# A change to a kernel

A Trainium2 kernel in raw Bass. Each change is traced through the code before it is run; then its result is given, and at the end why.

## The inputs

From the reference program:

~~~python
kernel_name = 'mk_decoder_preln_d1_seqx_r4_23ee3c'
~~~

The reference program's inputs, by name, type and shape:

~~~text
x: float32 [4, 512, 512]
ctx_512: float32 [4, 512, 128]
L0_attn_weight_qkv: float32 [3072, 512]
L0_attn_weight_proj: float32 [512, 2048]
L0_ffn_gate_w: float32 [8, 512]
L0_ffn_w1: float32 [8, 352, 512]
L0_ffn_w2: float32 [8, 352, 512]
L0_ffn_w3: float32 [8, 512, 352]
L0_ffn_sw1: float32 [704, 512]
L0_ffn_sw2: float32 [704, 512]
L0_ffn_sw3: float32 [512, 704]
~~~

## The kernel

This version passes the check below. Parts that the changes do not touch are left out, as marked.

~~~python
from collections import namedtuple
from contextlib import ExitStack
import concourse.bass as bass
from concourse import mybir
P = 128
ALU = mybir.AluOpType
ACT = mybir.ActivationFunctionType
AX_X = mybir.AxisListType.X
F32 = mybir.dt.float32
F32R = mybir.dt.float32r
BF16 = mybir.dt.bfloat16
BATCH, SEQ, HID = 4, 512, 512
TOK_TILES = SEQ // P
TILES = BATCH * TOK_TILES
KC = HID // P
# ... lines 16 to 27 left out
for batch, steps in ((2, [(0, s) for s in (0, 2, 4, 6, 8, 10, 11, 12, 13, 14, 15)]),
                     (3, [(1, s) for s in (0, 1, 6, 8, 9, 10, 11, 12, 13, 14)] + [(2, 1)])):
    tiles = [batch * TOK_TILES + t for t in range(TOK_TILES)]
    for at, ops in zip(steps, [[("stats", tiles[0])], [("stats", tiles[1])], [("stats", tiles[2])],
                               [("stats", tiles[3]), ("gather", batch)], [("norm", batch)],
                               [("stage", tiles[0])], [("stage", tiles[1])], [("xt", tiles[0]), ("stage", tiles[2])],
                               [("xt", tiles[1]), ("stage", tiles[3])], [("xt", tiles[2])], [("xt", tiles[3])]]):
# ... lines 35 to 54 left out
S_FIRST = 30
# ... lines 56 to 58 left out
for at, us in ((6, (0, 1)), (7, (2, 3)), (8, (4, 5)), (10, (10, 11)), (11, (12, 13)), (12, (14, 15)), (18, (24, 25)),
               (19, (26, 27)), (20, (28, 29))):
    START_END[3, at] = [("first_s", u) for u in us]
for at, us in ((9, (6, 7)), (13, (16, 17)), (17, (20, 21))):
# ... lines 63 to 65 left out
def attention_steps(first, last):
    ops = []
    for b in range(BATCH):
        plan = side_work(b, first, last)
        for s in range(UNITS + (5 if b == BATCH - 1 and last else 0)):
# ... lines 71 to 78 left out
            ops += [("out", int(c[1]), b if s > UNITS else b - 1) for c in plan.get(s, []) if c[0] == "y"]
            ops += LATE_TILES.get((b, s), []) if first else []
            ops += START_CHAINS.get((b, s), []) if last else []
            if s <= UNITS + 1 and done % TOK_TILES == 0 and (done >= TOK_TILES or not first):
                ops.append(("pv", done // TOK_TILES - 1))
            if s <= UNITS and (done >= 0 or not first):
                ops.append(("turn", done))
            ops += START_END.get((b, s), []) if last else []
    return ops
# ... lines 88 to 131 left out
def moments(eng, count, src, st, first, n, s_var):
    for t in range(n):
        tile_moments(eng, count, src, st, first, t)
    gather_moments(eng, count, st, first, n, s_var)
def tile_moments(eng, count, src, st, first, t):
    count.mark(eng.bn_stats(st["stats"][:, first + t, :], src[:, t, :]))
def gather_moments(eng, count, st, first, n, s_var):
    tiles = slice(first, first + n)
    eng.wait_ge(count.sem, count.start + count.n)
    count.mark(eng.memset(st["nt"][:, tiles], 0.0))
    for t in range(first, first + n):
        ready = count.mark(eng.bn_aggr(st["mv"][:, t, :], st["stats"][:, t, :]))
    eng.wait_ge(count.sem, ready)
    eng.tensor_scalar(st["ve"][:, tiles], st["mv"][:, tiles, 1], EPS, None, ALU.add).then_inc(s_var, 1)
def roots(eng, count, st, first, n, s_pow, pow_value):
    tiles = slice(first, first + n)
# ... lines 148 to 153 left out
KV, XG, XD = 8, 4, 16
# ... lines 155 to 158 left out
ITEMS = BATCH * KV
S_UNITS = XG * TOK_TILES
VW = 32
def turns_in(m, k):
    if k == 2 and m + 1 < ITEMS:
        return [("m", m + 1)]
    if k == 4 and m % 2 == 0 and m + 4 < ITEMS:
        return [("q", m // 2 + 2)]
    if k == 4 and m % KV == 1 and m + KV < ITEMS:
        return [("k", m // KV + 1)]
# ... lines 169 to 174 stand in the diff
        at = S_FIRST + S_UNITS * m + 2 * k
        units = [("s", n) for n in (at, at + 1) if n < S_UNITS * ITEMS]
        ops += units[0:1]
        if m < ITEMS:
            ops += [("st", 2 * k + 1), ("st", 2 * k)]
        ops += units[1:]
# ... lines 181 to 186 stand in the diff
def taken(kind, n):
    return sum(what != "o" for what, _ in X_TURNS[:X_TURNS.index((kind, n)) + 1])
def score_of(u):
# ... lines 190 to 194 left out
EXPERTS, WIDE, SHARED = 8, 352, 704
# ... lines 196 to 201 left out
TOP = 2
N_ROUTED = (TOP * BATCH * SEQ - EXPERTS) // P + EXPERTS
N_SMALL = EXPERTS + 1
N_BIG = (N_ROUTED - N_SMALL) // 2
assert 2 * N_BIG + N_SMALL == N_ROUTED
N_SLOT = N_BIG + N_SMALL
BIG = 2 * P
SORTED = N_ROUTED * P
THRESHOLDS = BATCH * SEQ // BIG
WC = 3
ROWS_LAST = WIDE - 2 * P
TAIL_TILES = 5
HEAD_TILES = TILES - TAIL_TILES
N_Y = HEAD_TILES + N_ROUTED + TAIL_TILES
RING = 3
Y_RING = 4
SMALL_AT = [(2 * i + 1) * N_SLOT // (2 * N_SMALL) for i in range(N_SMALL)]
BIG_AT = [s for s in range(N_SLOT) if s not in SMALL_AT]
# ... lines 220 to 227 stand in the diff
        for _ in range(2 if COLUMN[s] < N_BIG else 1):
            steps.append(Step(x, 2 + s, x, True, True))
            x += 1
    for t in range(TAIL_TILES):
        steps += [Step(x + t, 2 + N_SLOT + n, x + t, n == 0, n == 1) for n in range(2)]
    return steps
# ... lines 234 to 236 left out
LOAD_FIRST = [min(i for i, s in enumerate(FFN) if s.load == n) for n in range(N_LOAD)]
# ... lines 238 to 240 left out
TAIL_AT = X_FIRST[HEAD_TILES + N_ROUTED]
def routed(n):
    return n - HEAD_TILES if HEAD_TILES <= n < HEAD_TILES + N_ROUTED else None
def tile_of(n):
    return n if n < HEAD_TILES else n - N_ROUTED
def tiles_of(s):
# ... lines 247 to 259 stand in the diff
PICK_STEP = LAST_LOGITS + 1
RANK_STEP = PICK_STEP + 2
def mixed_tile(n):
    return n // 4 * 2 + n % 2, n // 2 % 2
def mixed_before(i):
    plan = {4: 4, 5: 8, 6: 13, 7: 18, 8: 23, 9: 28}
    return plan.get(i - TAIL_AT, 0) if i < N_FFN else TOP * TILES
def build(nc, x, ctx_in, w_qkv_t, w_proj_t, gate_t, w1_t, w2_t, w3_t, kinds, out):
# ... lines 268 to 271 left out
    gate_v = gate_t.rearrange("(c p) e -> p c e", p=P)
# ... lines 273 to 275 left out
    with ExitStack() as whole:
        def sem(name):
            return whole.enter_context(nc.semaphore(name))
        def keep(name, shape, dt=F32):
            return whole.enter_context(nc.sbuf_tensor(name, shape, dt))
# ... lines 281 to 283 left out
        norm = {n: keep(n, [P, TILES] + w) for n, w in (("stats", [6]), ("mv", [2]), ("ve", []), ("rstd", []),
                                                        ("nt", []))}
        mv, rstd = norm["mv"], norm["rstd"]
# ... lines 287 to 291 left out
        s_var = sem("s_var")
# ... lines 293 to 323 left out
        s_qt = sem("s_qt")
# ... lines 325 to 335 left out
        s_xmax = sem("s_xmax")
# ... lines 337 to 341 left out
        s_od = sem("s_od")
        s_to = sem("s_to")
        s_xs = sem("s_xs")
        s_st = sem("s_st")
        s_xe = sem("s_xe")
        s_xpv = sem("s_xpv")
        s_oe = sem("s_oe")
        s_gw = sem("s_gw")
        s_fn = sem("s_fn")
# ... lines 351 to 359 left out
        s_blank = sem("s_blank")
# ... lines 361 to 367 left out
        s_wd = [[sem(f"s_w{k}{n}") for n in range(RING)] for k in (1, 2, 3)]
        s_a1, s_a2, s_a3 = (sem(f"s_a{n}") for n in (1, 2, 3))
# ... lines 370 to 377 left out
        s_y = sem("s_y")
        s_ya = sem("s_ya")
        s_yd = sem("s_yd")
# ... lines 381 to 387 stand in the diff
        pa = ExitStack()
        def sba(name, shape, dt=F32):
            return pa.enter_context(nc.sbuf_tensor(name, shape, dt))
        xh = sba("xh", [P, KC, BATCH * SEQ], F32R)
        with ExitStack() as come:
            staged = come.enter_context(nc.sbuf_tensor("staged", [P, KC, BATCH * SEQ], F32))
        xl = sba("xl", [P, KC, BATCH * SEQ], F32R)
# ... lines 395 to 401 left out
        qh = sba("qh", [P, QPG, SEQ], F32R)
        ql = sba("ql", [P, QPG, SEQ], F32R)
        kh = sba("kh", [P, 2, SEQ], F32R)
        kl = sba("kl", [P, 2, SEQ], F32R)
        v_t = sba("v_t", [P, SEQ])
# ... lines 407 to 412 left out
        ah = sba("ah", [P, QPG, SEQ], F32R)
        al = sba("al", [P, QPG, SEQ], F32R)
        mask = sba("mask", [P, SEQ])
# ... lines 416 to 420 left out
        def sbb(name, shape, dt=F32):
            return pb.enter_context(nc.sbuf_tensor(name, shape, dt))
        xn = sbb("xn", [P, TOK_TILES, HID])
        ctx_s = sbb("ctx_s", [P, TOK_TILES, KV * XD])
        ctx_p = sbb("ctx_p", [P, TOK_TILES, KV * XD])
        vx = sbb("vx", [P, 2, KV, TOK_TILES, VW])
        k_raw = sbb("k_raw", [P, SEQ])
        k_hi = sbb("k_hi", [P, SEQ])
        k_lo = sbb("k_lo", [P, SEQ])
        q_raw = sbb("q_raw", [P, SEQ])
        q_hi = sbb("q_hi", [P, SEQ])
        q_lo = sbb("q_lo", [P, SEQ])
# ... lines 433 to 435 left out
        k3 = sbb("k3", [P, KV, SEQ])
        q3 = sbb("q3", [P, 4, 2, SEQ])
        o_t = sbb("o_t", [P, 2, SEQ])
        xp = sbb("xp", [P, 2, XG, TOK_TILES, SEQ])
# ... lines 440 to 443 left out
        def sbc(name, shape, dt=F32):
            return pc.enter_context(nc.sbuf_tensor(name, shape, dt))
        def block_of_weights(n):
            w12h, w3h = sbc(f"w12h{n}", [P, KC, 2, WIDE], F32R), sbc(f"w3h{n}", [P, WC, HID], F32R)
            with ExitStack() as come:
                w12_raw = come.enter_context(nc.sbuf_tensor(f"w12_raw{n}", [P, KC, 2, WIDE], F32))
                w3_raw = come.enter_context(nc.sbuf_tensor(f"w3_raw{n}", [P, WC, HID], F32))
            w12l, w3l = sbc(f"w12l{n}", [P, KC, 2, WIDE], F32R), sbc(f"w3l{n}", [P, WC, HID], F32R)
            return w12_raw, w3_raw, w12h, w12l, w3h, w3l
        pd = ExitStack()
        fn_all = pd.enter_context(nc.sbuf_tensor("fn_all", [P, TILES, HID], F32))
        pd.close()
        weights_2 = block_of_weights(2)
# ... lines 457 to 491 left out
        back = sbc("back", [P, N_SMALL])
        rev = sbc("rev", [P, EXPERTS])
        full = sbc("full", [P, 2, THRESHOLDS])
# ... lines 495 to 502 stand in the diff
        gate_ps = ps[:, LOGIT, 0:EXPERTS * TILES].rearrange("p (t e) -> p t e", t=TILES)
        rank_ps = ps[:, RANK, 0:EXPERTS * (TILES + 1)]
        rows_x = nc.dram_tensor("rows_x", (SORTED, HID), F32).ap()
        rows_y = nc.dram_tensor("rows_y", (SORTED, HID), F32).ap()
        k_way = nc.dram_tensor("k_way", (2, X_PART, KV, SEQ), F32).ap()
        q_way = nc.dram_tensor("q_way", (2, X_PART, 2 * XG, SEQ), F32).ap()
        m_way = nc.dram_tensor("m_way", (2, 2, 2, 2, SEQ), F32).ap()
        block = whole.enter_context(nc.Block())
        @block.sync
        def _(sp):
# ... lines 513 to 530 left out
            def to_rows(way, hi, lo, s_hi, s_lo, value, s_kept):
                low_at = 1 if hi is k_hi else 2
# ... lines 533 to 548 left out
            def take_keys(b, part):
                kvs = slice(part * KV // 2, (part + 1) * KV // 2)
                sp.wait_ge(s_xks, 48 * (b + 1))
                if b:
                    sp.wait_ge(s_st, S_UNITS * (KV * (b - 1) + kvs.stop))
# ... lines 554 to 556 left out
            def take_queries(m):
                sp.wait_ge(s_xqs, 48 * (m // 2 + 1))
                if m >= 4:
                    sp.wait_ge(s_st, S_UNITS * (m - 3))
                for side in range(2):
                    at = m % 2 * XG + side
                    sp.dma_start(q3[side * SLOT:side * SLOT + X_PART, m % 4, :, :],
                                 q_way[m // 2 % 2, :, at:at + 3:2, :]).then_inc(s_xq3[m % 4], 16)
# ... lines 565 to 576 left out
            for side in range(2):
                sp.dma_start(k3[side * SLOT + X_PART:side * SLOT + X_ROWS, :, :],
                             q3[0:2, 0, 0:1, :].to_broadcast([2, KV, SEQ])).then_inc(s_one, 16)
# ... lines 580 to 590 left out
            def load_piece(which, load):
                buf = load % RING
                if 2 <= load < 2 + N_SLOT:
                    col = COLUMN[load - 2]
                    block = sp.value_load(slot_i[0:1, col:col + 1], min_val=0, max_val=EXPERTS - 1)
                else:
                    block = EXPERTS + (load if load < 2 else load - 2 - N_SLOT)
                if load >= RING:
                    last = LOAD_LAST[load - RING]
                    if which < 2:
                        sp.wait_ge((s_h1, s_h2)[which], last + 1)
                    else:
                        sp.wait_ge(s_y, last + 1)
                if which < 2:
                    sp.dma_start(w12_raw[buf][:, :, which, :], (w1_v, w2_v)[which][:, :, bass.ds(block * WIDE, WIDE)])\
                        .then_inc(s_wd[which][buf], 16)
                else:
                    sp.dma_start(w3_raw[buf][:, :, :], w3_t[bass.ds(block * WIDE, WC * P), :]
                                 .rearrange("(i p) n -> p i n", p=P)).then_inc(s_wd[which][buf], 16)
            def row_of(q):
                s = FFN[X_FIRST[HEAD_TILES + q]].load - 2
                col, second = COLUMN[s], q - tiles_of(s)[0]
                return col * BIG + second * P if col < N_BIG else N_BIG * BIG + (col - N_BIG) * P
            def take_rows(q):
                if q >= 4:
                    sp.wait_ge(s_ft, HEAD_TILES + q - 4 + 1)
# ... lines 617 to 620 left out
            def blank(q):
                if q == 0:
                    sp.wait_ge(s_zero, 1)
                sp.dma_start(rows_x[q * P:(q + 1) * P, :], w3_raw[0][:, 0, :]).then_inc(s_blank, 16)
            for m in range(ITEMS):
                if m + 1 < ITEMS:
                    move_maxima(m + 1)
                if m + 3 < ITEMS:
                    take_queries(m + 3)
                if m % KV == KV // 2 and m + KV < ITEMS:
                    take_keys(m // KV + 1, 0)
                if m % KV == 0 and m:
                    take_keys(m // KV, 1)
# ... lines 634 to 636 left out
                    else:
                        keep_keys(n)
                        if n + 1 < BATCH:
                            context(n + 1)
# ... lines 641 to 652 stand in the diff
            sp.wait_ge(s_sort, 16 * TOP * TILES)
            for q in range(2):
                take_rows(q)
            sp.wait_ge(s_ft, HEAD_TILES)
            for which in range(3):
                load_piece(which, 2)
            for q in range(2, 4):
                take_rows(q)
            for i in range(N_FFN + 2):
                for q in range(4, N_ROUTED):
                    if X_FIRST[HEAD_TILES + q - 4] == i + 1:
                        take_rows(q)
                for load in range(RING, N_LOAD):
                    if LOAD_LAST[load - RING] == i:
                        load_piece(0, load)
                        load_piece(1, load)
                for load in range(RING, N_LOAD):
                    if LOAD_LAST[load - RING] == i - 2:
                        load_piece(2, load)
                for q in range(N_ROUTED):
                    if X_LAST[HEAD_TILES + q] == i - 2:
# ... lines 674 to 684 left out
        def _(pool):
# ... lines 686 to 692 left out
            pool.affine_select(out=mask[:, SEQ - P:], in_=mask[:, SEQ - P:], compare_op=ALU.is_ge, fill=MASKED, base=0,
                               pattern=[[-1, P]], channel_multiplier=1).then_inc(s_cst, 1)
            def power(b, value):
                tiles = slice(b * TOK_TILES, (b + 1) * TOK_TILES)
                pool.wait_ge(s_var, value)
                pool.tensor_tensor(rstd[:, tiles], norm["ve"][:, tiles], half[:, :], ALU.pow).then_inc(s_pow, 1)
# ... lines 699 to 703 left out
            pool.tensor_tensor(q3[0:2, 0, 0, :].bitcast(F32R), one[0:2].to_broadcast([2, SEQ]), one[0:2].to_broadcast([2, SEQ]), ALU.mult)\
                .then_inc(s_pc, 1)
            def both_parts(raw, hi, lo, s_hi, s_lo, n):
                pool.tensor_tensor(hi[:, :].bitcast(F32R), raw[:, :], one.to_broadcast([P, SEQ]), ALU.mult).then_inc(s_hi, 1)
# ... lines 708 to 724 left out
            def order_keys(b):
# ... lines 726 to 728 left out
                shape = [P, TOK_TILES, XD, KV]
# ... lines 730 to 732 left out
            def build_values(b):
                pool.wait_ge(s_ctx, 16 * b + 16)
                if b >= 2:
                    pool.wait_ge(s_xpv, KV * (b - 1))
                ctx_h = ctx_s[:, :, :].rearrange("p t (k d) -> p k t d", k=KV)
                shape = [P, TOK_TILES, XD]
                for kv in range(KV):
# ... lines 740 to 742 left out
            def split_maxima(m):
                pool.wait_ge(s_xmax, S_UNITS * (m + 1))
# ... lines 745 to 752 left out
            def add_result(n):
                pool.wait_ge(s_od, n + 1)
                at = n % KV * XG * XD
                dst = res[:, :, :].rearrange("p (b t) c -> p b t c", b=BATCH)[:, n // KV, :, at:at + XG * XD]
                pool.tensor_tensor(dst, xo[:, n % 2].rearrange("p (t h) d -> p t (h d)", t=TOK_TILES), dst, ALU.add)\
                    .then_inc(s_to, 1)
# ... lines 759 to 765 left out
            def cross(m):
                b, kv = m // KV, m % KV
                if m == KV:
                    pool.wait_ge(s_res, GROUPS * TILES + 1)
                    pool.memset(w3_raw[0][:, 0, :], 0.0).then_inc(s_zero, 1)
                if m + 1 < ITEMS:
                    split_maxima(m + 1)
                if kv == 1 and b < BATCH - 1:
                    power_next(b)
                if b == BATCH - 1 and 4 <= kv < 7:
                    power(kv - 4, 2 * BATCH + kv - 3)
                if m == 0:
                    clear_values(1)
                if kv == 0 and b + 1 < BATCH:
                    order_keys(b + 1)
                for kind, n in turns_in(m, 4):
                    if kind == "q":
                        split_queries(n)
                    else:
                        split_keys(n)
                        build_values(n)
                if m >= 2:
                    add_result(m - 2)
            def power_next(b):
                tiles = slice(0, TOK_TILES)
                pool.wait_ge(s_var, BATCH + b + 2)
                pool.tensor_tensor(rstd[:, tiles], norm["ve"][:, tiles], half[:, :], ALU.pow).then_inc(s_pow, 1)
            for m in range(ITEMS + 2):
                cross(m)
            pool.wait_ge(s_to, ITEMS)
# ... lines 796 to 817 left out
            pool.wait_ge(s_blank, 16 * N_ROUTED)
            pool.wait_ge(s_fn, TILES)
            for t in range(TILES):
                for r in range(TOP):
                    pool.indirect_dma_start(rows_x, bass.IndirectOffsetOnAxis(ap=place[:, r, t:t + 1], axis=0),
                                            fn_all[:, t, :], None).then_inc(s_sort, 16)
            for n in range(Y_RING):
                pool.wait_ge(s_ys[n], 16 * len(range(n, N_ROUTED, Y_RING)))
# ... lines 826 to 833 left out
        def _(pe):
# ... lines 835 to 893 left out
            def turn_up(kind, n):
# ... lines 895 to 899 left out
                elif kind == "q":
                    pe.wait_ge(s_xn2, TOK_TILES * (n // (KV // 2) + 1))
                    at = n % (KV // 2) * P
# ... lines 903 to 908 left out
                ins.then_inc({"k": s_kt, "q": s_qt, "m": s_mt}[kind], 1)
            def score(u, bank):
                m = u // S_UNITS
                if u % S_UNITS == 0:
                    pe.wait_ge(s_xk3[m % KV // (KV // 2)], 32 * (m // KV + 1))
# ... lines 914 to 916 left out
                pe.matmul(ps[:, bank, :], q3[rows, m % 4, h // 2, i * P:(i + 1) * P].bitcast(F32R),
                          k3[rows, m % KV, :].bitcast(F32R), start=True, stop=True).then_inc(s_xs, 1)
            def first_score(u, g, place, c):
                if u < 2:
                    chain_taken(g, place, c + (c + u) % 2)
                elif u not in (LATE_FIRST, LATE_FIRST + 1):
                    pe.wait_ge(s_xmax, u - 1)
# ... lines 924 to 928 left out
            def group(g, place):
                for op, c, t, k in walk(place):
                    if op[0] == "first_t":
                        if op[1] == "m":
                            pe.wait_ge(s_xmax, 20)
# ... lines 934 to 954 left out
                    elif op[0] == "pv":
                        b, h = op[1] // QPG, op[1] % QPG
                        pe.wait_ge(s_tl, turns_done(g, t))
                        for j in reversed(range(TOK_TILES)):
# ... lines 959 to 963 left out
                            if j == TOK_TILES // 2 and place == LAST:
                                for u in START_MID.get(op[1], ()):
                                    first_score(u, g, place, c)
                        pv.then_inc(s_pv, 1)
                    elif op[0] == "out":
                        i, b = op[1:]
                        if i == 0:
                            pe.wait_ge(s_al, N_HEAD * g + QPG * (b + 1))
                            pe.wait_ge(s_wl, N_SPLIT * g + (N_SPLIT if b >= 0 else 0))
                            if place == LAST and b == BATCH - 1:
                                pe.wait_ge(s_xmax, LATE_FIRST)
# ... lines 975 to 1005 left out
            def cross(m):
                for op in cross_steps(m):
                    if op[0] == "t":
                        kind, n = op[1:]
                        at = X_TURNS.index((kind, n))
                        if X_TURNS[at - 1][0] == "o":
                            pe.wait_ge(s_od, X_TURNS[at - 1][1] + 1)
                        else:
                            pe.wait_ge(s_ta, taken(*X_TURNS[at - 1]))
                        if kind != "o":
                            turn_up(kind, n)
                        else:
                            pe.wait_ge(s_oe, n + 1)
                            for i in range(TOK_TILES):
                                ins = turned(pe, ps[:, XT, i * P:(i + 1) * P], o_t[:, n % 2, i * P:(i + 1) * P],
                                             ident[:, :])
                            ins.then_inc(s_ot, 1)
                    elif op[0] == "s":
                        u = op[1]
                        pe.wait_ge(s_xmax, max(S_FIRST, u - 2))
                        score(u, XS + u % 3)
                    elif op[0] == "st":
                        h, t, n = block_of(op[1])
                        if n == 0:
                            pe.wait_ge(s_m3[m % 2], 32 * (m // 2 + 1))
                        n += S_UNITS * m
                        if n >= 3:
                            pe.wait_ge(s_xe, n - 2)
# ... lines 1034 to 1039 stand in the diff
                            pe.wait_ge(s_vx, n // KV + 1)
                            if n:
                                pe.wait_ge(s_oe, n)
                        pe.wait_ge(s_xe, S_UNITS * m - 2 * (TOK_TILES - 1 - j))
                        for h in range(XG):
                            ins = pe.matmul(ps[VW * h:VW * (h + 1), XO, :], vx[:, n // KV % 2, n % KV, j, :],
                                            xp[:, n % 2, h, j, :], start=(j == 0), stop=(j == TOK_TILES - 1),
# ... lines 1047 to 1057 stand in the diff
                return TURN + at % 2
            def turn_row(bank, src):
                for c in range(KC):
                    ins = turned(pe, ps[:, bank, c * P:(c + 1) * P], src[:, c * P:(c + 1) * P], ident[:, :])
                return ins
            def turn_for_logits(t):
                pe.wait_ge(s_fn, t + 1)
                turn_row(bank_of_turn("g", t), fn_all[:, t, :]).then_inc(s_gt, 1)
            def turn_x(n):
                bank = bank_of_turn("x", n)
                if routed(n) is not None:
                    q = routed(n)
                    pe.wait_ge(s_xr[q % 4], 16 * (q // 4) + 16)
                    src = mixed[:, q % 4, :]
                elif n < HEAD_TILES:
                    src = fn_all[:, n, :]
                else:
                    pe.wait_ge(s_fn, TILES + TAIL_TILES)
                    src = fn[:, tile_of(n) - HEAD_TILES, :]
                turn_row(bank, src).then_inc(s_ft, 1)
            def logits(t):
                pe.wait_ge(s_gh, t + 1)
                if t == 0:
                    pe.wait_ge(s_gw, 16)
                for c in range(KC):
                    ins = pe.matmul(gate_ps[:, t, :], xg[:, t % 2, c, :], gate_s[:, c, :], start=(c == 0), stop=True,
                                    skip_group_check=True)
                ins.then_inc(s_lg, 1)
# ... lines 1086 to 1093 left out
            def hidden(i):
                step = FFN[i]
                buf, xb = step.load % RING, step.x % 2
                first = LOAD_FIRST[step.load] == i
                if X_FIRST[step.x] == i:
                    pe.wait_ge(s_fl, step.x + 1)
                for k in range(2):
                    if first:
# ... lines 1102 to 1104 left out
                    products(pe, ps[:, (H1, H2)[k], 0:WIDE],
                             [(f[:, xb, c, :], w[buf][:, c, k, :])
                              for w, f in ((w12h, x_h), (w12l, x_h), (w12h, x_l)) for c in range(KC)])\
                        .then_inc((s_h1, s_h2)[k], 1)
                    if k == 0:
                        for n in turns_of(i):
                            turn_x(n)
            def turn_hidden(i):
# ... lines 1113 to 1115 left out
                for k in range(WC):
                    n = P if k + 1 < WC else ROWS_LAST
                    ins = turned(pe, ps[0:n, HT, k * P:(k + 1) * P], hid[:, i % 2, k * P:k * P + n], ident[:, :])
                ins.then_inc(s_ht, 1)
            def results(i):
# ... lines 1121 to 1125 left out
                if step.opens and n >= 2:
                    vector = routed(n - 2) is None
                    pe.wait_ge(s_yd if vector else s_ya, taken_by(n - 2, vector))
                pairs = []
                for a, w in ((hh, w3h), (hh, w3l), (hl, w3h)):
                    for k in range(WC):
                        rows = P if k + 1 < WC else ROWS_LAST
                        pairs.append((a[0:rows, i % 2, k, :], w[buf][0:rows, k, :]))
                for m, (lhs, rhs) in enumerate(pairs):
# ... lines 1135 to 1148 stand in the diff
                        logits(t - 1)
                if i:
                    turn_hidden(i - 1)
                if len(logits_in(i)):
                    logits(logits_in(i)[-1])
# ... lines 1154 to 1161 left out
        def _(act):
# ... lines 1163 to 1194 left out
            for n, behind in PROLOGUE:
                act.wait_ge(s_g, n + 1)
                take(n, 0, n % 2).then_inc(s_q, 1)
                for t in behind:
                    early_high(t)
                if len(behind):
# ... lines 1201 to 1203 left out
            def take_turned(kind, n):
                act.wait_ge({"k": s_kt, "q": s_qt, "m": s_mt}[kind], n + 1)
# ... lines 1206 to 1249 left out
            def cross(m):
                for op in cross_steps(m):
                    if op[0] == "st":
                        h, t, n = block_of(op[1])
                        n += S_UNITS * m
                        act.wait_ge(s_st, n + 1)
                        act.activation(xp[:, m % 2, h, t, :], ps[:, XST + n % 3, :], ACT.Exp,
# ... lines 1257 to 1267 stand in the diff
                    act.wait_ge(s_lg, t - 1)
                act.copy(xg[:, t % 2], ps[:, TURN + TURNS.index(("g", t)) % 2, :].rearrange("p (c n) -> p c n", c=KC))\
                    .then_inc(s_gh, 1)
            def high_x(n):
                act.wait_ge(s_ft, n + 1)
                if n >= 2:
                    act.wait_ge(s_h2, X_LAST[n - 2] + 1)
                act.copy(x_h[:, n % 2], ps[:, TURN + TURNS.index(("x", n)) % 2, :].rearrange("p (c n) -> p c n", c=KC))\
                    .then_inc(s_fh, 1)
            def high_w(which, load):
                buf = load % RING
                act.wait_ge(s_wd[which][buf], 16 * (load // RING) + 16)
                if which < 2:
                    act.copy(w12h[buf][:, :, which, :], w12_raw[buf][:, :, which, :])\
                        .then_inc((s_a1, s_a2)[which], 1)
                else:
                    act.copy(w3h[buf][:, :, :], w3_raw[buf][:, :, :]).then_inc(s_a3, 1)
            def silu(i):
# ... lines 1286 to 1288 left out
                act.activation(hid[:, i % 2, :], ps[:, H1, 0:WIDE], ACT.Silu).then_inc(s_si, 1)
            def high_hidden(i):
# ... lines 1291 to 1293 left out
                act.copy(hh[:, i % 2].rearrange("p k n -> p (k n)"), ps[:, HT, 0:WC * P]).then_inc(s_hh, 1)
            def take_result(n):
                q = routed(n)
                act.wait_ge(s_y, X_LAST[n] + 1)
# ... lines 1298 to 1320 stand in the diff
                    high_hidden(i - 1)
                if i and LOAD_FIRST[FFN[i].load] == i:
                    high_w(2, FFN[i].load)
                if i >= 2 and routed(FFN[i - 2].y) is not None:
# ... lines 1325 to 1330 left out
        def _(dve):
# ... lines 1332 to 1339 left out
            def moments_of(b):
                dve.wait_ge(s_x[b], 16)
                moments(dve, count, res[:, b * TOK_TILES:(b + 1) * TOK_TILES, :], norm, b * TOK_TILES, TOK_TILES, s_var)
            def roots_of(b):
                roots(dve, count, norm, b * TOK_TILES, TOK_TILES, s_pow, b + 1)
# ... lines 1345 to 1374 left out
            def maxima(g, u):
                w = (u % TOK_TILES + 1) * P
                dve.wait_ge(s_s, N_UNIT * g + u + 1)
                dve.tensor_tensor_reduce(probs[u % 4][:, 0:w], ps[:, S_BANK + u % 2, 0:w], mask[:, SEQ - w:],
# ... lines 1379 to 1405 left out
            res_b = res[:, :, :].rearrange("p (b t) c -> p b t c", b=BATCH)
            def query(b, t):
                at = "p (a d j) -> p a j d"
                dve.tensor_scalar(xn[:, t, :].rearrange(at, d=XD, j=2 * XG),
                                  res_b[:, b, t, :].rearrange("p (a j d) -> p a j d", d=XD, j=2 * XG), mv[:, t, 0:1],
# ... lines 1411 to 1414 left out
            def maximum(u, bank):
# ... lines 1416 to 1420 left out
                dve.tensor_reduce(xmax[:, m % 2, h % 2, h // 2, i:i + 1], ps[:, bank, :], AX_X, ALU.max,
                                  negate=True).then_inc(s_xmax, 1)
# ... lines 1423 to 1440 left out
            def group(g, place, base):
# ... lines 1442 to 1445 left out
                for op, c, t, k in walk(place):
# ... lines 1447 to 1482 left out
                    if late is not None and op[0] == "score":
# ... lines 1484 to 1497 left out
                    elif op[0] == "pv":
                        for u in START_MID.get(op[1], ()) if place == LAST else ():
# ... lines 1500 to 1521 left out
            def norm_piece(b, kv, k):
                if b == BATCH - 1:
                    if 2 <= kv < 5 and k % 2:
                        if k == 1:
                            dve.wait_ge(s_to, KV * (kv - 1))
                        tile_moments(dve, count, res_b[:, kv - 2], norm, (kv - 2) * TOK_TILES, k // 2)
                    if 3 <= kv < 6 and k == 0:
                        gather_moments(dve, count, norm, (kv - 3) * TOK_TILES, TOK_TILES, s_var)
                    if 5 <= kv and k == 0:
                        roots(dve, count, norm, (kv - 5) * TOK_TILES, TOK_TILES, s_pow, 2 * BATCH + kv - 4)
                    return
                if b == 0 and kv == 0 and k % 2:
                    tile_moments(dve, count, res_b[:, 1], norm, 0, k // 2)
                if kv >= TOK_TILES and k == 3 and b + 2 < BATCH:
                    tile_moments(dve, count, res_b[:, b + 2], norm, 0, kv - TOK_TILES)
                if (kv, k) == (1, 0):
                    gather_moments(dve, count, norm, 0, TOK_TILES, s_var)
                if (kv, k) == (2, 0):
                    roots(dve, count, norm, 0, TOK_TILES, s_pow, BATCH + 2 + b)
                if (kv, k) in QUERY_AT:
                    t = QUERY_AT.index((kv, k))
                    if t == 0:
                        dve.wait_ge(s_qt, KV // 2 * (b + 1))
                    query(b + 1, t)
            def divide(n, ready):
                dve.wait_ge(s_dve, ready)
                if n >= 2:
                    dve.wait_ge(s_to, n - 1)
                o = ps[:, XT, :].rearrange("p (g d) -> p g d", d=VW)
                dve.tensor_tensor(xo[:, n % 2], o[:, :, 0:XD],
                                  xrec[:, :].unsqueeze(2).to_broadcast([P, TOK_TILES * XG, XD]), ALU.mult)\
                    .then_inc(s_od, 1)
            def cross(m):
                pending = None
                for op in cross_steps(m):
                    if op[0] == "s":
                        maximum(op[1], XS + op[1] % 3)
# ... lines 1559 to 1564 stand in the diff
                        n = op[2]
# ... lines 1566 to 1576 stand in the diff
                                  x_h[:, n % 2].bitcast(F32), ALU.subtract).then_inc(s_fl, 1)
            def low_w(which, load):
                buf = load % RING
                dve.wait_ge((s_a1, s_a2, s_a3)[which], load + 1)
                if which < 2:
                    lo, hi, raw = w12l[buf][:, :, which, :], w12h[buf][:, :, which, :], w12_raw[buf][:, :, which, :]
# ... lines 1583 to 1588 stand in the diff
                dve.tensor_tensor(hid[:, i % 2, :], ps[:, H2, 0:WIDE], hid[:, i % 2, :], ALU.mult).then_inc(s_hd, 1)
            def low_hidden(i):
                dve.wait_ge(s_hh, i + 1)
                dve.tensor_tensor(hl[:, i % 2].rearrange("p k n -> p (k n)"), ps[:, HT, 0:WC * P],
                                  hh[:, i % 2].rearrange("p k n -> p (k n)").bitcast(F32), ALU.subtract).then_inc(s_hl, 1)
            def add_result(n):
# ... lines 1595 to 1598 left out
                dve.tensor_tensor(res[:, t, :], ps[:, HY + n % 2, :], res[:, t, :], ALU.add).then_inc(s_yd, 1)
# ... lines 1600 to 1631 left out
            def places():
# ... lines 1633 to 1645 left out
                count.seal(dve, dve.tensor_scalar(shift[:, :], begins[:, 0, :], -float(P), float((N_ROUTED - 1) * P),
# ... lines 1647 to 1659 left out
            def slots():
# ... lines 1661 to 1669 left out
                                                  ALU.is_ge))
                count.seal(dve, dve.tensor_reduce(back_f[:, :], grid_b[:, :, :], AX_X, ALU.add))
                count.seal(dve, dve.tensor_scalar(free_f[:, :], back_f[:, :], float(EXPERTS), None, ALU.is_ge))
                count.seal(dve, dve.scalar_tensor_tensor(small, small, float(EXPERTS), free_f[:, :], ALU.subtract, ALU.mult))
# ... lines 1674 to 1701 stand in the diff
                    low_w(2, FFN[i].load)
                if i >= 2 and FFN[i - 2].closes and routed(FFN[i - 2].y) is None:
                    add_result(FFN[i - 2].y)
# ... lines 1705 to 1710 left out
                if TAIL_AT - 1 - TAIL_TILES <= i < TAIL_AT - 1:
                    normal_row(fn[:, i - (TAIL_AT - 1 - TAIL_TILES), :], HEAD_TILES + i - (TAIL_AT - 1 - TAIL_TILES))
# ... lines 1713 to 1716 left out
def kernel(x, ctx_512, L0_attn_weight_qkv, L0_attn_weight_proj, L0_ffn_gate_w, L0_ffn_w1, L0_ffn_w2, L0_ffn_w3,
# ... lines 1718 to 1747 left out
    out = nc.dram_tensor("out", (BATCH, SEQ, HID), F32, kind="ExternalOutput").ap()
# ... lines 1749 to 1751 left out
~~~

## The check

Each version is built for the chip and then run in the instruction-level simulator with its race detector on. The run must end, and the outputs must be finite and agree with the reference within bounds. A version can fail by a data race, a semaphore race, a deadlock, NaN or inf, wrong values, a read of memory that it has not written, or a refusal by the build. The simulator fills memory that was never written with NaN and refuses most reads of bytes that still belong to an earlier tile.

## Change 1, to the kernel above

~~~diff
--- before.py
+++ after.py
@@ -169,6 +169,10 @@
     if k == 6 and m >= 2:
         return [("o", m - 2)]
     return []
+END = ITEMS - 1
+EARLY_FFN = {(END - 1, 3): [("both", 0)], (END - 1, 5): [("both", 1)], (END, 1): [("both", 2)],
+             (END, 3): [("row", t) for t in range(TOK_TILES)],
+             (END + 1, 1): [("x", 0)], (END + 1, 3): [("x_low", 0), ("g", 0)]}
 def cross_steps(m):
     ops = []
     for k in range(8):
@@ -181,6 +185,7 @@
         ops += [("t",) + turn for turn in turns_in(m, k)]
         if 1 <= m <= ITEMS and k % 2:
             ops.append(("pv", k // 2))
+        ops += [("f",) + op for op in EARLY_FFN.get((m, k), [])]
         ops.append(("end", k))
     return ops
 X_TURNS = FIRST_TURNS + [op[1:] for item in range(ITEMS + 2) for op in cross_steps(item) if op[0] == "t"]
@@ -220,8 +225,8 @@
 COLUMN = {s: n for n, s in enumerate(BIG_AT + SMALL_AT)}
 Step = namedtuple("Step", "x load y opens closes")
 def ffn_steps():
-    steps = []
-    for t in range(HEAD_TILES):
+    steps = [Step(t, n, t, n == 0, n == 1) for n in range(2) for t in range(2)]
+    for t in range(2, HEAD_TILES):
         steps += [Step(t, n, t, n == 0, n == 1) for n in range(2)]
     x = HEAD_TILES
     for s in range(N_SLOT):
@@ -247,13 +252,12 @@
     return [routed(FFN[i].x) for i in range(LOAD_FIRST[2 + s], LOAD_LAST[2 + s] + 1)]
 def taken_by(n, vector):
     return sum((routed(m) is None) == vector for m in range(n + 1))
-EARLY_LOGITS, STEP_LOGITS = 4, 3
+LOGITS_FROM = [1, 4, 7, 10, 13, TILES]
 def logits_in(i):
-    first = min(TILES, EARLY_LOGITS + STEP_LOGITS * i)
-    return range(first, min(TILES, first + STEP_LOGITS))
+    return range(*LOGITS_FROM[i:i + 2]) if i + 1 < len(LOGITS_FROM) else range(0)
 def turns_of(i):
     return [x for x in range(N_Y) if X_FIRST[x] == i + 1]
-TURNS = [("g", 0), ("x", 0)] + [("g", t) for t in range(1, EARLY_LOGITS)]
+TURNS = [("x", 0), ("g", 0)]
 for step_n in range(N_FFN):
     TURNS += [("x", x) for x in turns_of(step_n)] + [("g", t) for t in logits_in(step_n)]
 LAST_LOGITS = max(i for i in range(N_FFN) if len(logits_in(i)))
@@ -381,7 +385,7 @@
         s_ys = [sem(f"s_ys{n}") for n in range(Y_RING)]
         s_back = [sem(f"s_back{n}") for n in range(8)]
         s_mix = sem("s_mix")
-        H1, H2, HT, HY, TURN, LOGIT, RANK = 0, 1, 2, 3, 5, 7, 7
+        H1, H2, HT, HY, TURN, LOGIT, RANK = 0, 1, 2, 6, 3, 5, 5
         XST, XS, XO, XT = 0, 3, 6, 7
         def first_bank(u):
             return (G_BANK if u < LATE_FIRST else S_BANK) + u % 2
@@ -495,8 +499,9 @@
         upto = sbc("upto", [P, EXPERTS, EXPERTS])
         before_t = sbc("before_t", [P, P], BF16)
         ones_b = sbc("ones_b", [P, P], BF16)
+        weights_1 = block_of_weights(1)
+        sbc("behind", [P, 3 * SEQ])
         gate_s = sbc("gate_s", [P, KC, EXPERTS])
-        weights_1 = block_of_weights(1)
         weights = [block_of_weights(0), weights_1, weights_2]
         w12_raw, w3_raw, w12h, w12l, w3h, w3l = ([w[k] for w in weights] for k in range(6))
         pc.close()
@@ -641,12 +646,13 @@
                 for q in (2 * (m - KV - 1), 2 * (m - KV - 1) + 1):
                     if 0 <= q < N_ROUTED:
                         blank(q)
-                if m >= ITEMS - 2:
-                    load_piece(m - (ITEMS - 2), 0)
-            sp.wait_ge(s_blank, 16 * N_ROUTED)
-            load_piece(2, 0)
-            sp.wait_ge(s_to, ITEMS)
-            sp.dma_start(gate_s[:, :, :], gate_v).then_inc(s_gw, 16)
+                if m == END - 4:
+                    sp.dma_start(gate_s[:, :, :], gate_v).then_inc(s_gw, 16)
+                if END - 4 <= m < END - 1:
+                    if m == END - 2:
+                        sp.wait_ge(s_blank, 16 * N_ROUTED)
+                    load_piece(m - (END - 4), 0)
+            sp.wait_ge(s_xpv, ITEMS)
             for which in range(3):
                 load_piece(which, 1)
             sp.wait_ge(s_tab, 1)
@@ -1034,6 +1040,10 @@
                         rows = half_of(h, X_ROWS)
                         pe.matmul(ps[:, XST + n % 3, :], k3[rows, m % KV, t * P:(t + 1) * P].bitcast(F32R),
                                   q3[rows, m % 4, h // 2, :].bitcast(F32R), start=True, stop=True).then_inc(s_st, 1)
+                    elif op[:2] == ("f", "g"):
+                        turn_for_logits(op[2])
+                    elif op[:2] == ("f", "x"):
+                        turn_x(op[2])
                     elif op[0] == "pv":
                         j, n = op[1], m - 1
                         if j == 0:
@@ -1047,11 +1057,10 @@
                                             tile_position=(0, VW * h))
                         if j == TOK_TILES - 1:
                             ins.then_inc(s_xpv, 1)
-            for m in range(ITEMS + 2):
-                cross(m)
-            pe.wait_ge(s_to, ITEMS)
             def bank_of_turn(kind, n):
                 at = TURNS.index((kind, n))
+                if at == 0:
+                    pe.wait_ge(s_xmax, S_UNITS * ITEMS)
                 if at >= 2:
                     before, m = TURNS[at - 2]
                     pe.wait_ge(s_gh if before == "g" else s_fl, m + 1)
@@ -1135,14 +1144,15 @@
                     ins = pe.matmul(ps[:, HY + n % 2, :], lhs, rhs, start=(step.opens and m == 0),
                                     stop=(step.closes and m == len(pairs) - 1))
                 ins.then_inc(s_y, 1)
-            turn_for_logits(0)
-            turn_x(0)
-            for t in range(1, EARLY_LOGITS):
-                turn_for_logits(t)
-                logits(t - 1)
-            logits(EARLY_LOGITS - 1)
+            for m in range(ITEMS + 1):
+                cross(m)
+            pe.wait_ge(s_xe, S_UNITS * ITEMS)
             for i in range(N_FFN):
                 hidden(i)
+                if i == 0:
+                    cross(ITEMS + 1)
+                    logits(0)
+                    pe.wait_ge(s_od, ITEMS)
                 for t in logits_in(i):
                     turn_for_logits(t)
                     if t > logits_in(i)[0]:
@@ -1257,11 +1267,13 @@
                                        scale=X_SCALE).then_inc(s_xe, 1)
                     elif op[0] == "t" and op[1] != "o":
                         take_turned(op[1], op[2])
+                    elif op[:2] == ("f", "g"):
+                        take_for_logits(op[2])
+                    elif op[:2] == ("f", "x"):
+                        high_x(op[2])
                     elif op == ("pv", TOK_TILES - 1):
                         act.wait_ge(s_xpv, m)
                         act.copy(o_t[:, (m - 1) % 2, :], ps[:, XO, :]).then_inc(s_oe, 1)
-            for m in range(ITEMS + 2):
-                cross(m)
             def take_for_logits(t):
                 act.wait_ge(s_gt, t + 1)
                 if t >= 2:
@@ -1298,23 +1310,19 @@
                 if q >= Y_RING:
                     act.wait_ge(s_ys[q % Y_RING], 16 * (q // Y_RING))
                 act.copy(y_s[:, q % Y_RING, :], ps[:, HY + n % 2, :]).then_inc(s_ya, 1)
-            act.wait_ge(s_to, ITEMS)
-            take_for_logits(0)
-            high_x(0)
-            high_w(0, 0)
-            for t in range(1, EARLY_LOGITS):
-                take_for_logits(t)
-            high_w(1, 0)
-            high_w(2, 0)
+            for m in range(ITEMS + 2):
+                cross(m)
             for i in range(N_FFN):
                 ahead = FFN[i + 1].load if i + 1 < N_FFN and LOAD_FIRST[FFN[i + 1].load] == i + 1 else None
-                if ahead is not None:
+                if ahead is not None and ahead > 1:
                     high_w(0, ahead)
                 silu(i)
                 for n in turns_of(i):
                     high_x(n)
                 for t in logits_in(i):
                     take_for_logits(t)
+                if ahead == 1:
+                    high_w(0, ahead)
                 if ahead is not None:
                     high_w(1, ahead)
                 if i:
@@ -1559,6 +1567,12 @@
                     if op[0] in ("s", "end") and pending is not None:
                         divide(*pending)
                         pending = None
+                    if op[:2] == ("f", "both"):
+                        first_w(op[2])
+                    elif op[:2] == ("f", "row"):
+                        early_row(op[2])
+                    elif op[:2] == ("f", "x_low"):
+                        low_x(op[2])
                     if op[0] == "end" and m < ITEMS:
                         norm_piece(m // KV, m % KV, op[1])
                     if op[:2] == ("t", "o"):
@@ -1566,11 +1580,12 @@
                         dve.wait_ge(s_ot, n + 1)
                         o = ps[:, XT, :].rearrange("p (g d) -> p g d", d=VW)
                         pending = n, count.mark(dve.reciprocal(xrec[:, :], o[:, :, XD]))
-            for m in range(ITEMS + 2):
-                cross(m)
-            dve.wait_ge(s_to, ITEMS)
             def normal_row(dst, t):
                 normal(dst, t).then_inc(s_fn, 1)
+            def early_row(t):
+                if t == 0:
+                    dve.wait_ge(s_qt, KV // 2 * BATCH)
+                normal_row(fn_all[:, t, :], t)
             def low_x(n):
                 dve.wait_ge(s_fh, n + 1)
                 dve.tensor_tensor(x_l[:, n % 2], ps[:, TURN + TURNS.index(("x", n)) % 2, :].rearrange("p (c n) -> p c n", c=KC),
@@ -1583,6 +1598,14 @@
                 else:
                     lo, hi, raw = w3l[buf][:, :, :], w3h[buf][:, :, :], w3_raw[buf][:, :, :]
                 dve.tensor_tensor(lo, raw, hi.bitcast(F32), ALU.subtract).then_inc((s_b1, s_b2, s_b3)[which], 1)
+            def first_w(which):
+                dve.wait_ge(s_wd[which][0], 16)
+                if which < 2:
+                    dve.tensor_copy(w12h[0][:, :, which, :], w12_raw[0][:, :, which, :])\
+                        .then_inc((s_a1, s_a2)[which], 1)
+                else:
+                    dve.tensor_copy(w3h[0][:, :, :], w3_raw[0][:, :, :]).then_inc(s_a3, 1)
+                low_w(which, 0)
             def gated(i):
                 dve.wait_ge(s_h2, i + 1)
                 dve.wait_ge(s_si, i + 1)
@@ -1674,28 +1697,29 @@
                 count.seal(dve, dve.tensor_tensor(small, small, back_f[:, :], ALU.add))
                 count.seal(dve, dve.tensor_scalar(slot_f[:, :], slot_f[:, :], float(EXPERTS - 1), None, ALU.min))
                 dve.tensor_copy(slot_i[:, :], slot_f[:, :]).then_inc(s_tab, 1)
-            for t in range(EARLY_LOGITS):
-                normal_row(fn_all[:, t, :], t)
-            low_x(0)
-            for which in range(2):
-                low_w(which, 0)
-            for t in logits_in(0):
-                normal_row(fn_all[:, t, :], t)
-            moments(dve, count, res_b[:, BATCH - 1], norm, TILES - TOK_TILES, TOK_TILES, s_var)
-            low_w(2, 0)
+            for m in range(ITEMS + 1):
+                cross(m)
             for i in range(N_FFN):
                 ahead = FFN[i + 1].load if i + 1 < N_FFN and LOAD_FIRST[FFN[i + 1].load] == i + 1 else None
-                if ahead is not None:
+                if ahead is not None and ahead > 1:
                     low_w(0, ahead)
                 for n in turns_of(i):
                     low_x(n)
+                if i == 0:
+                    cross(ITEMS + 1)
                 gated(i)
+                if ahead == 1:
+                    low_w(0, ahead)
                 if ahead is not None:
                     low_w(1, ahead)
                 if i == 0:
+                    dve.wait_ge(s_to, ITEMS)
+                if i == 1:
                     roots(dve, count, norm, TILES - TOK_TILES, TOK_TILES, s_pow, 3 * BATCH)
                 for t in logits_in(i + 1):
                     normal_row(fn_all[:, t, :], t)
+                if i == 0:
+                    moments(dve, count, res_b[:, BATCH - 1], norm, TILES - TOK_TILES, TOK_TILES, s_var)
                 if i:
                     low_hidden(i - 1)
                 if i and LOAD_FIRST[FFN[i].load] == i:
~~~

### Trace

1. The hunks in order:
- `EARLY_FFN` adds ("f", ...) ops to `cross_steps`: both 0 at (30,3), both 1 at (30,5), both 2 at (31,1), rows 0..3 at (31,3), x 0 at (32,1), x_low 0 and g 0 at (32,3). END is 31.
- `ffn_steps` interleaves tiles 0 and 1 over loads 0 and 1.
- `LOGITS_FROM` replaces the old ranges, and `TURNS` now starts with x 0, then g 0.
- Banks become HY = 6, 7, TURN = 3, 4, LOGIT = RANK = 5; H1, H2, HT stay 0, 1, 2.
- `weights_1` moves in SBUF, with a 6 KiB pad named `behind`.
- SP issues the gate load at m = 27 and load 0 at m = 27..29; load 1 then waits `s_xpv` 32.
- PE gets f/g and f/x branches, `bank_of_turn` gains a wait on `s_xmax`, the prologue goes, and `cross(33)` moves into i == 0.
- ACT gets the same branches and loses load 0's `high_w`.
- DVE gets `first_w`, `early_row`, an early `low_x`, and moved moments and roots.

2. Tables. FFN begins (x0, load 0), (x1, load 0), (x0, load 1), (x1, load 1). `turns_of(0)` is [1], and `logits_in` gives 1..3, 4..6, 7..9, 10..12, 13..15, then nothing. `TURNS` is x0, g0, x1, g1, g2, g3 and so on. PE issues x0 at (32,1), g0 at (32,3), x1 inside `hidden(0)`, then g1..g3, which matches. y0 accumulates in bank 6 and y1 in bank 7, so the interleaved groups do not share a zero region. This closes.

3. PSUM handover. Score units number 512. At m = 30, k = 0 the units are 30+480 = 510 and 511, the last. Banks 3..5 are therefore free at `s_xmax` 512, and `pe.wait_ge(s_xmax, S_UNITS * ITEMS)` stands before x0, the first use of bank 3. g0 in bank 4 and logits in bank 5 follow on PE. Banks 0..2 are released by `pe.wait_ge(s_xe, S_UNITS * ITEMS)` before `hidden(0)`. Bank 6 is released by the o-turn of item 31, which waits `s_oe` 32, and bank 7 by `pe.wait_ge(s_od, ITEMS)`. All of these precede the first results. This closes.

4. Who increments `s_a1..3`? DVE increments for load 0, and ACT for load 1 onward. ACT's `high_w(0, 1)` comes at i == 1, after `silu(0)`, which depends on `hidden(0)`. That waits `s_fl` 1, a DVE increment at (32,3), behind all three `first_w` calls. DVE's increments thus come first, so no mixed-up count arises.

5. `early_row` at DVE (31,3) writes `fn_all[:, 0..3, :]`. The statistics of tiles 0..3 are gathered at m = 27 and rooted at m = 29 (kv = 5), so rstd is ready. If the C area starts where the B area starts, as the wait suggests, those four rows of 2 KiB each are exactly `xn`, 8 KiB. `dve.wait_ge(s_qt, 16)` waits for PE's last transposes out of it. The write side closes as far as the base addresses can be read.

6. Who orders the first read of `fn_all[:, 0, :]`? At (32,1) PE runs `turn_x(0)`. For n < HEAD_TILES that function says only `src = fn_all[:, n, :]`, with no `s_fn` wait. The `s_fn` wait stands in `turn_for_logits`: `pe.wait_ge(s_fn, t + 1)`. Before the change `turn_for_logits(0)` ran directly ahead of `turn_x(0)` and covered it. Now g 0 comes at (32,3), two substeps after x 0. `bank_of_turn("x", 0)` has at == 0, so it waits only on `s_xmax` 512, which DVE reached at (30,0), before the rows at (31,3).

7. Could another PE wait cover it indirectly? PE's waits from (30,0) to (32,1):
- Score products of item 31 wait `s_m3` (maxima split by Pool after `s_xmax` 512, moved by SP) and `s_xe` (ACT).
- The turn m 31 at (30,2) and the o turns wait `s_ta`, `s_od` or `s_oe`, the m turn also Pool's `s_ml`. The turn o 29 at (31,6) follows o 28 in `X_TURNS`, so it waits `s_od` 29. That divide sits at DVE's (30,6) end, again before (31,3).
- pv 0 of item 31, just ahead of x 0 in (32,1), waits `s_vx`, `s_oe` 31 and `s_xe` 506.
- ACT's cross work from (30,0) up to x 0 waits `s_st`, `s_xpv`, the turn semaphores and, for m 31, `s_ms`. Its exps and copies up to there wait on nothing DVE does after (30,6).

The first PE wait that includes DVE's (31,3) is `s_od` 30 at (32,6), or `s_fn` 1 at (32,3). Both come after the read.

8. Does a FIFO or data order help? DVE and PE are different engines, and the Trainium skill's architecture page says they run in parallel and synchronize only through semaphores. PE may reach (32,1) while DVE is still in `first_w(2)`, which waits for a DMA, or in the row arithmetic. Nothing orders the DVE write of row 0 before PE's read. If the read really ran early it would take old bytes, but the missing edge exists on every schedule.

9. The other tiles. `turn_x(1)` has index 2 in `TURNS` and waits `s_fl` 1. DVE's `low_x(0)` comes after all four early rows in its program and waits the full path x0 → `s_ft` → `high_x` → `s_fh`. x 2 and later follow `s_fn` waits already made for g1..g3. Only x 0 is uncovered.

10. Deadlock check. DVE `low_x(0)` at (32,3) needs ACT `high_x(0)` at (32,1), which needs PE `turn_x(0)` at (32,1). PE's `cross(33)` sits after `hidden(0)`, which needs `s_fl` 1, and DVE's `cross(33)` sits after `low_x(1)`, whose x1 turn is inside `hidden(0)`. ACT's `cross(33)` holds no pv or take. No cycle appears. The moments of the last batch follow `dve.wait_ge(s_to, ITEMS)`, and the roots at i == 1 come before rows 12..15 are normalised.

11. Space and early DMA targets: base addresses rest on left-out allocations, so no total can be formed. The gate load and load 0 at m = 27..29 land in C-area bytes whose overlap with B cannot be read here, so nothing is concluded from them.

12. Weighing. The firm finding is the read of `fn_all[:, 0, :]` by `turn_x(0)` with no wait on `s_fn`, after the x and g turns swapped order. It should be reported as an unordered write and read between DVE and PE. Stale bytes or wrong values would be a second form of the same fault. Forecast: a data race.

Verdict before the run: it fails with a data race (chance of passing: 12 in 100).

### Result

The version failed with a data race.

~~~text
RaceCondition: Single-core race (core 0)
READ(fn_all) without proper synchronization with prior op WRITE(fn_all) which is DVE instruction #2323, but this READ is only synchronized with DVE instructions through #2316.
Prior Instruction I-22630 : DVE TensorScalarPtr wait:S[s_qt]>=16 out=[dt.float32@fn_all_set:[[8192, 128], [1, 512]]] in=[dt.float32@res_set:[[8192, 128], [1, 512]], dt.float32@mv_set:[[32, 128], [1, 1]], dt.float32@rstd_set:[[16, 128], [1, 1]]] op0=AluOpType.subtract reverse0=False op1=AluOpType.mult reverse1=False apply_transpose=False is_tensor_scalar_addr=False is_scalar_tensor_tensor=False is_tensor_tensor_scan=False negate_second_output=False  update:S[s_fn]++1
Current Instruction I-11263 :  PE Matmult wait:S[s_xmax]>=512 out=[dt.float32@ps_set+1536:[[4096, 128], [1, 128]]] in=[dt.float32@ident_set:[[128, 128], [1, 128]], dt.float32@fn_all_set:[[8192, 128], [1, 128]]] start_tensor_calc=True stop_tensor_calc=True is_transpose=True tile_size=(128, 128) tile_position=(0, 0) 
~~~

## Trying a fix

Step 6 found this fault. The message's write is DVE #2323, I-22630, the `early_row` write that increments `s_fn`; its read is I-11263, `turn_x(0)`, waiting for `s_xmax` 512 and ordered only through #2316. The repair must add the `s_fn` wait inside `turn_x`.

~~~diff
--- before.py
+++ after.py
@@ -1080,4 +1080,5 @@
                     src = mixed[:, q % 4, :]
                 elif n < HEAD_TILES:
+                    pe.wait_ge(s_fn, n + 1)
                     src = fn_all[:, n, :]
                 else:
~~~

Row n is finished when `s_fn` reaches n + 1, so every head turn is now ordered behind its row. Row 0 stands at DVE (31,3), which needs no PE work from (32,1) onward, so no cycle appears; later head rows are already counted by earlier logits turns. The remaining risk is a hidden overlap of `x_h`, `gate_s` or a weight block with buffers still in use, since their addresses rest on left-out allocations. Chance of passing: 80 in 100.

The patched version passed the check.

The run bears out the missing `s_fn` edge; the patched version was not run on a chip. The patch cures the fault and keeps the change; PE gives up only running x 0 ahead of row 0. For rows 1 on, the wait repeats existing order. "must add the `s_fn` wait inside `turn_x`" is too strong: PE's ("f", "x") branch would do. "already counted by earlier logits turns" is false of row 1: `s_fl` 1 orders it.

## Why change 1 failed

A read on one engine of bytes that another engine writes must be ordered after that write, by a wait of its own, by an earlier wait on the reading engine or through a chain of waits; an older count from the writing engine does not cover a later write. The rule comes from the message, and the architecture page of the Trainium skill agrees. In the passing kernel `turn_for_logits(0)` ran just before `turn_x(0)`, so its wait protected both reads. On a chip PE could therefore transpose stale bytes into the first tile's FFN input; not run.

The trace in hindsight. The forecast was right. Steps 6 and 7 decided it and hold. Step 9 gives too small a reason for x 4 to x 10: the `s_fn` waits of g1..g3 reach only 4, which covers rows 0 to 3. Rows 4 to 10 are covered by the waits of the later logits turns, all of which PE makes by i == 4, before it turns x 4 at i == 7. Step 5 rested on a guess that the C area starts where B starts, and step 11 left the early DMA targets open because the allocations are left out. The patched version, which adds only the wait, passes in the simulator; that supports the deadlock closure of step 10 and the PSUM handover of step 3 there, and settles nothing about a chip. No second fault showed.

To carry over. When a change swaps two consumers of one buffer on an engine, check whether the wait for the producer stood only in the one that used to run first.
